# A change to a kernel

A Trainium2 kernel in raw Bass. Each change is traced through the code before it is run; then its result is given, and at the end why.

## The inputs

From the reference program:

~~~python
kernel_name = 'mk_gnn_ffn_d1_gnn_r8_3ebd99'
~~~

The reference program's inputs, by name, type and shape:

~~~text
x: float32 [6250, 256]
src: int32 [206250]
dst: int32 [206250]
edge_weight: float32 [206250]
L0_gnn_W6: float32 [256, 256]
L0_gnn_b6: float32 [256]
L0_gnn_W7: float32 [256, 256]
L0_gnn_b7: float32 [256]
L0_gnn_Wp: float32 [256, 256]
L0_gnn_bp: float32 [256]
L0_ffn_gamma: float32 [256]
L0_ffn_beta: float32 [256]
L0_ffn_Wr: float32 [256, 8]
L0_ffn_br: float32 [8]
L0_ffn_W1: float32 [8, 256, 512]
L0_ffn_b1: float32 [8, 512]
L0_ffn_W2: float32 [8, 512, 256]
L0_ffn_b2: float32 [8, 256]
~~~

## The kernel

This version passes the check below. Parts that the changes do not touch are left out, as marked.

~~~python
from contextlib import ExitStack
import concourse.bass as bass
from concourse import mybir
F32 = mybir.dt.float32
BF16 = mybir.dt.bfloat16
I32 = mybir.dt.int32
U32 = mybir.dt.uint32
ALU = mybir.AluOpType
ACT = mybir.ActivationFunctionType
AX_X = mybir.AxisListType.X
RMAX = bass.bass_isa.ReduceOp.max
P = 128
# ... lines 13 to 17 left out
GROWS = 64
# ... lines 19 to 21 left out
X_LOADS = 5
STATS_FROM = 3
PT = 2
# ... lines 25 to 27 left out
CHUNKS = 24
CT = 30
DT = CHUNKS * CT
TW = 7
LOOP_GROUPS = 96
STEP_FROM = 3
GROUP_AT = [7 * s + 2 for s in range(GPI)]
# ... lines 35 to 46 stand in the diff
def ceil_div(a, b):
    return -(-a // b)
class Links:
    def __init__(self, eng, sem):
        self.eng, self.sem, self.base, self.n = eng, sem, 0, 0
    def at(self, base):
        self.base, self.n = base, 0
        return self
    def __call__(self, ins, wait=None):
# ... lines 56 to 61 left out
def gnn_moe_kernel(nc, A):
    x, src, dst, ew = A["x"], A["src"], A["dst"], A["edge_weight"]
    out = A["out"]
    N, D = A["n_nodes"], x.shape[1]
    E8 = src.shape[1]
    NG = A["n_groups"]
    NE = A["n_experts"]
    H = A["hidden"]
    KD = D // P
    HC = H // P
    NIT = E8 // (TG * GPI)
    FULL, REM = NG // GPI, NG % GPI
    NPAIR = ceil_div(N, PT * P)
    NB = NPAIR * PT
    XB_ALL = ceil_div(N, P)
# ... lines 77 to 79 left out
    ROW = D + 1
    LAST = N - (NPAIR - 1) * PT * P
    AWID = P + TW
    KEYS = XB_ALL * TW
    MID = KEYS // 2
    G0 = DT // TG
    L1_GROUPS = NG - G0
    TAIL = L1_GROUPS - LOOP_GROUPS
    ZROWS = NB * P + P
# ... lines 89 to 92 left out
    XB = NB // X_LOADS
    with ExitStack() as ctx:
        def sb(name, shape, dt=F32):
            return ctx.enter_context(nc.sbuf_tensor(name, shape, dt))
        def sem(name):
            return ctx.enter_context(nc.semaphore(name))
        def sems(name, n):
            return [sem(f"{name}{i}") for i in range(n)]
        table = [nc.dram_tensor(f"table{i}", (XB_ALL * P, ROW), F32, kind="Internal").ap() for i in range(2)]
        zsum = [nc.dram_tensor(f"zsum{i}", (ZROWS, ROW), F32, kind="Internal").ap() for i in range(2)]
# ... lines 103 to 109 stand in the diff
        src_i = sb("src_i", [P, E8], I32)
# ... lines 111 to 121 left out
        off_i = sb("off_i", [P, DT], I32)
# ... lines 123 to 127 left out
        iota_b = sb("iota_b", [P, P], BF16)
        iota_key = sb("iota_key", [P, KEYS + 1], BF16)
        row_f = sb("row_f", [P, 1])
        ident = sb("ident", [P, P])
        zrow = sb("zrow", [P, 2, PT, ROW])
# ... lines 133 to 139 stand in the diff
        ones_b = sb("ones_b", [P, P], BF16)
        next_of = sb("next_of", [P, NE])
# ... lines 142 to 147 left out
        sd_col = sb("sd_col", [P, NB])
        rs_out = sb("rs_out", [P, NB])
# ... lines 150 to 156 left out
        GAT_W = RING * TG * ROW
# ... lines 158 to 162 left out
        XP_W = XB_ALL * ROW
# ... lines 164 to 166 left out
        arena = sb("arena", [P, GAT_W + OHK_W + PART_W + CM_W + OHL_W + OHG_W + XP_W + A_W + SC_W])
        o_ohk = GAT_W
# ... lines 169 to 173 left out
        o_a = o_xp + XP_W
        o_sc = o_a + A_W
        def area(first, words):
            return arena[:, first:first + words]
# ... lines 178 to 183 left out
        xp = area(o_xp, XP_W).rearrange("p (h n) -> p h n", h=XB_ALL)
# ... lines 185 to 213 left out
        dif = area(o_a + E8, 2 * E8)
# ... lines 215 to 220 stand in the diff
                n = 1
# ... lines 222 to 229 left out
                    return a.rearrange("p (a b c) -> p a b c", a=shape[0], b=shape[1])
# ... lines 231 to 237 stand in the diff
        b2s = l2(D)[0:NE, :]
# ... lines 239 to 252 left out
        wsel = l2(PT, 2, NE)
# ... lines 254 to 271 stand in the diff
        n_blk_i = moe(NE).bitcast(I32)
# ... lines 273 to 276 left out
        first_f = moe(P)
# ... lines 278 to 284 stand in the diff
        di_bc = slow(WIN)
# ... lines 286 to 291 left out
        bank = [ctx.enter_context(nc.psum_tensor(f"bank{i}", [P, 512], F32)) for i in range(8)]
        def split(ap, a):
            return ap.rearrange("p (a n) -> p a n", a=a)
# ... lines 295 to 297 left out
        ps_b = [bank[i][:, 0:KEYS] for i in (3, 4)]
# ... lines 299 to 305 stand in the diff
        ps_b2 = split(bank[3][:, :], PT)
        ps_lg = split(bank[7][:, 0:PT * NE], PT)
# ... lines 308 to 314 stand in the diff
        src_in, w_in, x_in, consts_in, late_in = (sem(n) for n in ("src_in", "w_in", "x_in", "consts_in", "late_in"))
        zero_made, l2_consts_in = sem("zero_made"), sem("l2_consts_in")
# ... lines 317 to 322 stand in the diff
        do_closed, clamp_made, root_made, xp_scaled = (
            sem(n) for n in ("do_closed", "clamp_made", "root_made", "xp_scaled"))
        stats_made, rows_summed, f_links = (sem(n) for n in ("stats_made", "rows_summed", "f_links"))
        f_norm, f_T, f_xT, f_mm, f_feat = (sem(n) for n in ("f_norm", "f_T", "f_xT", "f_mm", "f_feat"))
        table_in = sems("table_in", 2)
        onehot_made, parts_made, built, added = (sem(n) for n in ("onehot_made", "parts_made", "built", "added"))
        zeroed, chunk_stored = sem("zeroed"), sem("chunk_stored")
# ... lines 330 to 334 left out
        zs_ready, z_mm, zc_ready = sem("zs_ready"), sem("z_mm"), sem("zc_ready")
        z_stored = sems("z_stored", 2)
        z_in = [sems(f"z_in{L}_", 2) for L in range(2)]
        din_made, din_root, din_links = sem("din_made"), sem("din_root"), sem("din_links")
        zr_made, T_mm, h_ready = sems("zr_made", 2), sems("T_mm", 2), sems("h_ready", 2)
        p_mm, p_out, p_stored = sem("p_mm"), sem("p_out"), sem("p_stored")
        xb_in, proj_mm, ln_links, x1_ready, u_ready, z_ready, zT_mm, zT_ready = (
            sem(n) for n in ("xb_in", "proj_mm", "ln_links", "x1_ready", "u_ready", "z_ready", "zT_mm", "zT_ready"))
        lg_mm, router_links, delta_ready, tanh_ready, wf_ready, wT_mm, wT_ready = (
# ... lines 344 to 353 stand in the diff
            sem(n) for n in ("xe_T", "xe_ready", "h_mm", "gelu_done", "y_mm", "y_ready"))
        out_stored = sem("out_stored")
        slow_first, slow_links, pass_moved = sem("slow_first"), sem("slow_links"), sem("pass_moved")
        win_s, win_mm, win_done, di_made = (sem(n) for n in ("win_s", "win_mm", "win_done", "di_made"))
        e_in, e_t, e_root, e_s, e_mm, pass_mm, pass_out, pass_stored = (
            sem(n) for n in ("e_in", "e_t", "e_root", "e_s", "e_mm", "pass_mm", "pass_out", "pass_stored"))
        do_in_table, idx_in = sem("do_in_table"), sem("idx_in")
        e_gathered, rows_stored = sem("e_gathered"), sem("rows_stored")
# ... lines 362 to 365 left out
        LOADED = 10
# ... lines 367 to 375 left out
        def pair_rows(t, b):
            return t[bass.ds(b * (PT * P), PT * P), :].rearrange("(t p) n -> p t n", p=P)
        PAIRS_FROM = STATS_FROM + X_LOADS
        ONES = 2 * (FULL - PAIRS_FROM) - NPAIR
        NORM_SLOT, XT_SLOT, PRODUCT_SLOT, FEAT_SLOT = (0, 3), (3, 6), (2, 5), (5, 7)
        assert 0 <= ONES
        def degree_iterations(eng, f, between=None):
# ... lines 383 to 390 left out
            def twos(it):
                first = it * 2 - (2 * PAIRS_FROM + ONES)
# ... lines 393 to 396 left out
        def wait_apart(eng, sem_, value):
            if not isinstance(value, int):
                eng.compute_val(value)
            eng.wait_ge(iota_made, 3)
            eng.wait_ge(sem_, value)
# ... lines 402 to 441 left out
        def pair_starts():
            slot, starts = 0, []
            for b in sorted(range(NPAIR), key=lambda b: (pair_from(b), b)):
                slot = max(slot, pair_from(b))
# ... lines 446 to 448 left out
        STARTS = pair_starts()
        SLOTS = STARTS[-1][0] + PAIR_SLOTS
        STAGES_AT = [[(i, b, n - slot) for i, (slot, b) in enumerate(STARTS) if 0 <= n - slot < PAIR_SLOTS]
# ... lines 452 to 460 stand in the diff
                exp_i[0:1, first:last], [eng.engine], min_val=0, max_val=NE - 1,
                skip_runtime_bounds_check_because="exp_i is clamped to 0..7 where it is made")
            return dict(zip(range(first, last), of))
        def experts_at(eng, j, first, last, of):
            if j == first or j == WHOLE or (j - first) % LOADED == 0:
                return experts_from(eng, max(j - 1, 0), min(j + LOADED, last, WHOLE if j < WHOLE else BLOCKS))
# ... lines 467 to 474 stand in the diff
                f(n, c if c < CHUNKS else None, j, n if n < L1_GROUPS else None, STAGES_AT[n])
# ... lines 476 to 478 left out
        def _(sp):
            sp.dma_start(src_i[:, :], src).then_inc(src_in, 16)
            sp.dma_start(w_sb[:, :], ew).then_inc(w_in, 16)
            for i in range(X_LOADS):
                rows = x[i * XB * P:(i + 1) * XB * P, :].rearrange("(t p) n -> p t n", p=P)
                sp.wait_ge(dve_setup, 1)
                sp.dma_start(x_all[:, i * XB:(i + 1) * XB], rows).then_inc(x_in, 16)
# ... lines 486 to 489 left out
            zero_rows = zrow[:, 0, 0, :]
            def zero_fill(L, first):
                sp.dma_start(zsum[L][first, :], zero_rows).then_inc(z_stored[L], 16)
            sp.wait_ge(zero_made, 1)
# ... lines 494 to 499 stand in the diff
                      (prev_l[0:1, 1:], dst[P - 1:P, 0:end])],
# ... lines 501 to 506 left out
            for i, loads in enumerate(again):
                sp.wait_ge(f_norm, ceil_div((i + 1) * E8, PT * D))
                for t, a in loads:
                    sp.dma_start(t, a).then_inc(late_in, 16)
            for i in range(TABLE0_PARTS):
                first, last = i * XB, min((i + 1) * XB, XB_ALL)
# ... lines 513 to 515 left out
            def store_group(L, n):
                m = L * L1_GROUPS + n
                base = sp.value_load(bg_i[0:1, G0 + n:G0 + n + 1], min_val=0, max_val=ZROWS - GROWS)
# ... lines 519 to 523 left out
            def store_rows(L, c):
                base = chunk_base(c)
# ... lines 526 to 547 left out
            def store_table(b):
                sp.wait_ge(p_out, b + 1)
                if isinstance(b, int) and b == NPAIR - 1:
                    sp.dma_start(table[1][b * PT * P:, :], xp[:, XB_ALL - 1]).then_inc(p_stored, 16)
                else:
                    sp.dma_start(pair_rows(table[1], b), xp[:, bass.ds(b * PT, PT)]).then_inc(p_stored, 16)
# ... lines 554 to 558 left out
                    sp.dma_start(t, a).then_inc(l2_consts_in, 16)
# ... lines 560 to 578 stand in the diff
                for L in range(2):
# ... lines 580 to 615 left out
                def layer2_slot(n, c, j, g, stages):
                    for i, b, s in stages:
# ... lines 618 to 621 left out
                        else:
                            sp.wait_ge(z_stored[1], 16 * (ZERO_FILLS[1] + min(n, L1_GROUPS)))
                            if b in MERGED_PAIRS:
                                sp.wait_ge(zd_stored[1], 16 * CHUNKS)
# ... lines 626 to 632 left out
                        store_group(1, g)
# ... lines 634 to 646 stand in the diff
                for L in range(2):
# ... lines 648 to 661 left out
                    with sp.Fori(0, NPASS) as w:
# ... lines 663 to 667 left out
                        sp.dma_start(zsum[L][bass.ds(w * WIN, WIN), :], zk[0:WIN, :]).then_inc(pass_stored, 16)
# ... lines 669 to 675 left out
                load_l2_consts()
# ... lines 677 to 698 stand in the diff
            sp.dma_start(out[0:whole, :].rearrange("(a r) n -> a (r n)", a=PARTS_OUT),
                         acc[0:whole, :].rearrange("(a r) n -> a (r n)", a=PARTS_OUT)).then_inc(out_stored, 16)
            sp.dma_start(out[whole:N, :], acc[whole:N, :]).then_inc(out_stored, 16)
            sp.wait_ge(out_stored, 32)
        @block.gpsimd
        def _(pool):
# ... lines 705 to 710 stand in the diff
            def gathers(L, n):
# ... lines 712 to 715 left out
                for j in range(TG):
                    col = (G0 + n) * TG + j
# ... lines 718 to 729 stand in the diff
                pool.wait_ge(y_ready, j + 1)
                if j and (j >= WHOLE or j % 2 == 0):
# ... lines 732 to 738 stand in the diff
                pool.wait_ge(src_in, 16)
                pool.wait_ge(table_in[0], 16 * TABLE0_PARTS)
                for n in range(L1_GROUPS):
                    gathers(0, n)
# ... lines 743 to 758 stand in the diff
                    pool.wait_ge(src_in, 16)
                    def one(g):
                        wait_apart(pool, idx_in, (g + L * GALL) * 16 + 16)
                        for j in range(TG):
                            pool.indirect_dma_start(gat[:, 0, j, :], None, table[L],
                                                    bass.IndirectOffsetOnAxis(ap=idx[:, j:j + 1], axis=0)
# ... lines 765 to 777 stand in the diff
            dve.memset(zrow[:, 0, 0, :], 0.0).then_inc(zero_made, 1)
            dve.memset(zc[:], 0.0)
# ... lines 780 to 797 stand in the diff
            step(dve.tensor_single_scalar(src_hi_i, src_i[:, :], 7, op=ALU.logical_shift_right))
# ... lines 799 to 810 left out
            def rsqrt_of(link, var):
                v, y, a, b = (rv[:, i, 0:var.shape[-1]] for i in range(4))
                half = rvi[:, 0:var.shape[-1]]
# ... lines 814 to 888 left out
# ... lines 889 to 900 stand in the diff
# ... lines 901 to 1030 left out
            def residual_and_norms(i, slot, sent_pairs):
# ... lines 1032 to 1039 left out
                normalize(xs, x1, norm_of(ln, x1)).then_inc(u_ready, 1)
# ... lines 1041 to 1047 stand in the diff
            def by_choice(ap):
                return ap.rearrange("p t k e -> p (t k) e")
            def router(i, b, slot):
# ... lines 1051 to 1067 left out
                route(dve.tensor_scalar(wtop[:, :, 0], dlt[:, 1, :], 0.5, 0.5, ALU.mult, ALU.add))
# ... lines 1069 to 1075 stand in the diff
                link = Links(dve, mask_links)
                first = float((NPAIR - 1) * PT * P)
                link(dve.tensor_scalar(valid, tok[:, NB - PT:NB], float(N), None, ALU.is_lt))
                link(dve.tensor_scalar(trash, tok[:, NB - PT:NB], TRASH - first, None, ALU.add))
                link(dve.scalar_tensor_tensor(out=idx_f[:, :, 0], in0=trash, scalar=-1.0, in1=valid, op0=ALU.mult,
                                              op1=ALU.mult))
# ... lines 1082 to 1088 stand in the diff
                dve.wait_ge(wT_mm, i + 1)
                place(dve.tensor_tensor(pos, ps_rank[:, 0:PT], bc_mid(next_of[:, :], PT), ALU.add), wait_apart)
                dve.tensor_tensor(next_of[:, :], next_of[:, :], ps_rank[:, PT], ALU.add)
                place(dve.tensor_tensor(chosen, chosen, pos.unsqueeze(2).broadcast_to([P, PT, 2, NE]), ALU.mult))
# ... lines 1093 to 1099 stand in the diff
            def pair_stage(i, b, s, slot, turn, sent_pairs):
                if s == 0:
                    scale_pair(1, b, i, slot, turn, i, False)
                if s == 1:
                    residual_and_norms(i, slot, sent_pairs)
                if s == 2:
                    router(i, b, slot)
# ... lines 1107 to 1112 stand in the diff
                if n == 4 * CHUNKS:
# ... lines 1114 to 1118 left out
                for i, b, s in stages:
# ... lines 1120 to 1133 stand in the diff
                link(dve.tensor_copy(n_blk_i, n_blk))
# ... lines 1135 to 1148 left out
                link(dve.scalar_tensor_tensor(out=first_f[:, 0:n], in0=at, scalar=float(P), in1=first_f[:, 0:n],
# ... lines 1150 to 1156 stand in the diff
                    link(dve.tensor_scalar(taken, taken, float(n), 0.0, ALU.add, ALU.max))
# ... lines 1158 to 1165 left out
            def block_weights(j, e):
                if j >= W1_RING:
                    dve.wait_ge(h_mm, j - W1_RING + 1)
                dve.tensor_copy(w1_e[:, j % W1_RING].rearrange("p k h -> p (k h)"),
                                w1_sb[:, bass.ds(e, 1)].rearrange("p a n -> p (a n)")).then_inc(w1_made, 1)
            def weights_ready():
                dve.wait_ge(w1_in, 16 * NE)
            def experts(first, last):
                of = None
                for j in range(first, last):
                    of = experts_at(dve, j, first, last, of)
                    block_weights(j, of[j])
            def weights_at(n):
                js = blocks_at(n)
                experts(js[0] + (2 if js[0] else 0), js[-1] + 3)
            def slow_layer(L):
                first, link, E_STEPS = Links(dve, slow_first), Links(dve, slow_links), 8
# ... lines 1183 to 1260 left out
            with dve.Else():
# ... lines 1262 to 1268 left out
                slow_layer(0)
# ... lines 1270 to 1286 stand in the diff
                r, n = s % RING, it * GPI + s
# ... lines 1288 to 1458 left out
            for s in range(REM):
# ... lines 1460 to 1465 stand in the diff
                for c in range(2):
# ... lines 1467 to 1532 left out
        def _(pe):
# ... lines 1534 to 1594 left out
                last.then_inc(z_mm, 1)
# ... lines 1596 to 1601 stand in the diff
                                            ident[:, :])
# ... lines 1603 to 1645 left out
            def second_bias(i):
                pe.wait_ge(wT_ready, i + 1)
                pe.wait_ge(x1_ready, i + 1)
# ... lines 1649 to 1654 stand in the diff
                if s == 2:
# ... lines 1656 to 1661 stand in the diff
                if s == 2:
                    logits(i)
                if s == 3:
                    second_bias(i)
            def layer2_slot(n, c, j, g, stages):
# ... lines 1667 to 1681 left out
                for i, _, s in stages[:1]:
                    stage_last(i, s)
# ... lines 1684 to 1689 stand in the diff
                if n == L1_GROUPS:
                    pe.wait_ge(zs_ready, 2 * L1_GROUPS)
                    pe.wait_ge(zc_ready, 2 * L1_GROUPS)
                    pe.wait_ge(zcd_ready[1], CHUNKS)
# ... lines 1694 to 1699 left out
                for i, _, s in stages[-1:]:
                    stage_first(i, i % 2, s)
# ... lines 1702 to 1707 stand in the diff
                    pe.wait_ge(xe_ready, j)
# ... lines 1709 to 1754 left out
            with pe.If(bad < 1):
# ... lines 1756 to 1782 left out
                    tail_pair(b)
# ... lines 1784 to 1789 stand in the diff
                for L in range(2):
# ... lines 1791 to 1810 left out
                    if L == 0:
                        with pe.Fori(0, NPAIR) as b:
# ... lines 1813 to 1822 stand in the diff
                for j in range(FRONT):
                    of = experts_at(pe, j, 0, FRONT, of)
                    block_step(j, of)
            of = None
            for j in range(FRONT, BLOCKS):
                of = experts_at(pe, j, FRONT, BLOCKS, of)
                block_step(j, of)
            block_down(BLOCKS - 1, of[BLOCKS - 1])
def kernel(**inputs):
# ... lines 1832 to 1837 left out
    ne, _, h = a["L0_ffn_W1"].shape
# ... lines 1839 to 1847 left out
    xp = np.zeros((rows, d), a["x"].dtype)
# ... lines 1849 to 1866 left out
    aps.update(n_nodes=n, n_groups=n_groups, n_experts=ne, hidden=h)
# ... lines 1868 to 1870 left out
~~~

## The check

Each version is built for the chip and then run in the instruction-level simulator with its race detector on. The run must end, and the outputs must be finite and agree with the reference within bounds. A version can fail by a data race, a semaphore race, a deadlock, NaN or inf, wrong values, a read of memory that it has not written, or a refusal by the build. The simulator fills memory that was never written with NaN and refuses most reads of bytes that still belong to an earlier tile.

## Change 1, to the kernel above

~~~diff
--- before.py
+++ after.py
@@ -35,12 +35,11 @@
 COMBINE_AFTER = 3
 EARLY_PAIRS, LOOP_PAIRS, TAIL_FROM = 9, 22, 4
 MERGED_PAIRS = 10, 11
-PAIR_SLOTS, PAIR_EVERY = 4, 3
+PAIR_SLOTS, PAIR_EVERY = 6, 3
 CAP = 6400
-PAY = 265
-XB_RING, W1_RING = 5, 4
-BLOCKS, LATE_PAIRS, PER_SLOT, FILL_FROM = 105, 2, 2, 40
-SEND_LAG = 5
+PAY = 264
+XB_RING, W1_RING, AHEAD = 8, 4, 6
+BLOCKS, LATE_PAIRS, PER_SLOT = 105, 2, 2
 PARTS_OUT = 16
 TINY_EW = 2.0 ** -15
 HUGE_EW = 2.0 ** 40
@@ -103,7 +102,8 @@
         rows_of = nc.dram_tensor("rows_of", (GALL * P, TG * ROW), F32, kind="Internal").ap()
         chunks = nc.dram_tensor("chunks", (CHUNKS * P, XB_ALL * AWID), F32, kind="Internal").ap()
         FILL, TRASH = NE * CAP, NE * CAP + P
-        sorted_x = nc.dram_tensor("sorted_x", (TRASH + PT * P, PAY), F32, kind="Internal").ap()
+        PLACES, LAST_ROWS = NE * CAP // P, NB * P - P
+        rows_x = nc.dram_tensor("rows_x", (NB * P, PAY), F32, kind="Internal").ap()
         acc = nc.dram_tensor("acc", (NB * P, D), F32, kind="Internal").ap()
         w_sb = sb("w_sb", [P, E8])
         rel = sb("rel", [P, E8])
@@ -133,7 +133,8 @@
         zr_all = sb("zr_all", [P, 2 * PT * D])
         zr = zr_all[:, :].rearrange("p (a t n) -> p a t n", a=2, t=PT)
         hT = sb("hT", [P, KD, PT * P])
-        pay0 = sb("pay0", [P, PAY])
+        iota_col = sb("iota_col", [P, PLACES], BF16)
+        no_part = sb("no_part", [1, P], BF16)[:, :]
         tok_i = sb("tok_i", [P, NB], I32)
         tok = sb("tok", [P, NB])
         tri = sb("tri", [P, P], BF16)
@@ -215,6 +216,7 @@
         iota_i = area(o_a, P).bitcast(I32)
         row_i = area(o_a + P, 1).bitcast(I32)
         key_i = area(o_a + 2 * P, KEYS).bitcast(I32)
+        col_n = area(o_a + 2 * P + KEYS, PLACES).bitcast(I32)
         def taker(first, last):
             at = [first]
             def take(*shape):
@@ -231,7 +233,6 @@
                 return a
             return take
         zx = taker(o_ohk, o_cm)(2, PT, PAY)
-        zx_i = area(o_ohk, 2 * PT * PAY).bitcast(I32).rearrange("p (a t n) -> p a t n", a=2, t=PT)
         l2 = taker(o_sc, o_sc + SC_W)
         wp = l2(KD, D)
         wr = l2(KD, NE)
@@ -254,18 +255,27 @@
         either = l2(PT * NE // 2).bitcast(BF16).rearrange("p (t e) -> p t e", t=PT)
         pos = l2(PT, NE)
         idx_f = l2(PT, 2)
-        idx_i = l2(2, PT, 2).bitcast(I32)
+        idx_i = l2(PT, 2).bitcast(I32)
+        col_i = l2(PT, 2).bitcast(I32)
+        lo_i = l2(PT, 2).bitcast(I32)
+        col_f = l2(PT, 2)
+        lo_t = l2(PT, 2)
+        tile_part = l2(PT)
+        row_part = l2(PT, 2)
+        oh_col = off_i[:, 0:PLACES].bitcast(BF16).rearrange("p (k n) -> p k n", k=2)
+        oh_part = off_i[:, PLACES:PLACES + 2 * P].bitcast(BF16).rearrange("p (k i n) -> p k i n", k=2, i=2)
         valid = l2(PT)
         trash = l2(PT)
         moe = taker(o_xp, o_sc)
         w1_sb = moe(NE, KD * H)
         w2_sb = moe(NE, HC * D)
         o_w1e = o_xp + NE * (KD * H + HC * D)
-        o_xe = o_w1e + W1_RING * KD * H + 2 * HC * P
         w1_e = moe(W1_RING, KD, H)
         hs = moe(2, HC, P)
         xe = moe(XB_RING, PAY)
-        row_e = area(o_xe, XB_RING * PAY).bitcast(I32).rearrange("p (r n) -> p r n", r=XB_RING)[:, :, PAY - 1:PAY]
+        row_e = moe(BLOCKS).bitcast(I32)
+        listed = moe(PLACES + 1).bitcast(I32)
+        last_row = moe(1)
         xeT = moe(2, KD, P)
         ye = moe(2, D)
         n_blk = moe(NE)
@@ -278,7 +288,6 @@
         exp_f = moe(P)
         first_i = moe(P).bitcast(I32)
         exp_i = moe(P).bitcast(I32)
-        fill_i = moe(NE).bitcast(I32)
         slow = taker(o_a + 6 * E8, o_sc)
         wbase = slow(1)
         relw = slow(TG)
@@ -299,7 +308,7 @@
         ps_ap = bank[2][:, 0:ROW]
         ps_seg = bank[0][:, 0:ROW]
         ps_z = bank[1][0:GROWS, 0:ROW]
-        ps_T = split(bank[6][:, :], KD)
+        ps_T = split(bank[4][:, :], KD)
         ps_f = split(bank[7][:, :], PT)
         ps_proj = split(bank[3][:, :], PT)
         ps_zT = split(bank[4][:, :], KD)
@@ -308,7 +317,8 @@
         ps_wT = split(bank[7][0:NE, P:(1 + PT) * P], PT)
         ps_rank = split(bank[4][:, 0:(PT + 1) * NE], PT + 1)
         ps_xe = split(bank[0][:, 0:KD * P], KD)
-        ps_h = [split(bank[i][:, :], HC) for i in (2, 5)]
+        ps_h = [split(bank[i][:, :], HC) for i in (2, 6)]
+        ps_list = bank[5][:, 0:PLACES]
         ps_y = bank[1][:, 0:D]
         ps_win = bank[5][:, 0:WIN]
         ps_pass = bank[0][0:WIN, 0:ROW]
@@ -317,6 +327,7 @@
         iota_made, dve_setup, src_made = sem("iota_made"), sem("dve_setup"), sem("src_made")
         part_made, rest_made = sem("part_made"), sem("rest_made")
         bad_made, bad_shared, setup_done = sem("bad_made"), sem("bad_shared"), sem("setup_done")
+        scale_made = sem("scale_made")
         scalars_made, late_used = sem("scalars_made"), sem("late_used")
         hi_ready, oh_made = sem("hi_ready"), sem("oh_made")
         squares_ready, act_lo_ready, deg_free = sem("squares_ready"), sem("act_lo_ready"), sem("deg_free")
@@ -344,10 +355,12 @@
             sem(n) for n in ("lg_mm", "router_links", "delta_ready", "tanh_ready", "wf_ready", "wT_mm", "wT_ready"))
         b2_mm, acc_ready, acc_stored, place_links, placed, mask_links = (
             sem(n) for n in ("b2_mm", "acc_ready", "acc_stored", "place_links", "placed", "mask_links"))
-        sent = sem("sent")
+        rows_zeroed = sem("rows_zeroed")
+        x_stored, hot_ready, list_mm = sem("x_stored"), sem("hot_ready"), sem("list_mm")
+        list_closed, list_copied, last_row_made = sem("list_closed"), sem("list_copied"), sem("last_row_made")
         w1_in, w2_in = sem("w1_in"), sem("w2_in")
-        count_links, counted, pay0_made, filled = (
-            sem(n) for n in ("count_links", "counted", "pay0_made", "filled"))
+        count_links, counted, row_made = (
+            sem(n) for n in ("count_links", "counted", "row_made"))
         xe_in = sems("xe_in", XB_RING)
         w1_made, y_added = sem("w1_made"), sems("y_added", 2)
         xe_T, xe_ready, h_mm, gelu_done, y_mm, y_ready = (
@@ -452,9 +465,9 @@
                      for n in range(SLOTS)]
         WHOLE = 2 * ceil_div((NPAIR - LATE_PAIRS) * PT * P * 2 - NE * (2 * P - 1), 2 * P)
         FRONT = PER_SLOT * (SLOTS - L1_GROUPS)
-        LISTED_AT = STARTS[NPAIR - LATE_PAIRS - 1][0] + PAIR_SLOTS - 1
-        assert STARTS[-1][1] == NPAIR - 1 and LISTED_AT + 2 * SEND_LAG - PAIR_SLOTS - 2 < L1_GROUPS + 1
-        assert 4 * CHUNKS < LISTED_AT and FRONT + XB_RING < FILL_FROM and FILL_FROM + NE < WHOLE
+        LISTED_AT = STARTS[NPAIR - LATE_PAIRS - 1][0] + 3
+        COPIED_AT = LISTED_AT + 3
+        assert [b for _, b in STARTS[-LATE_PAIRS:]] == list(range(NPAIR - LATE_PAIRS, NPAIR)) and 4 * CHUNKS < LISTED_AT and COPIED_AT < L1_GROUPS and WHOLE % 2 == 0
         def experts_from(eng, first, last):
             eng.wait_ge(counted, 1 if last <= WHOLE else 2)
             _, of = nc.values_load_multi_w_load_instructions(
@@ -467,8 +480,6 @@
             return of
         def blocks_at(n):
             return range(PER_SLOT * (n - L1_GROUPS), PER_SLOT * (n - L1_GROUPS + 1)) if n >= L1_GROUPS else range(0)
-        SENDS_AT = [[(i, n - slot - SEND_LAG) for i, (slot, b) in enumerate(STARTS) if n - slot - SEND_LAG in (0, 1)]
-                    for n in range(SLOTS + SEND_LAG)]
         def layer2_slots(f):
             for n in range(SLOTS):
                 c, j = n // 4, n % 4
@@ -494,6 +505,9 @@
             for L in range(2):
                 for i in range(TAIL_FILLS):
                     zero_fill(L, slice(ZROWS - (i + 1) * P, ZROWS - i * P))
+            for t in range(NB - LATE_PAIRS * PT, NB):
+                sp.dma_start(rows_x[t * P:(t + 1) * P, 0:ROW], zero_rows).then_inc(rows_zeroed, 16)
+                sp.dma_start(rows_x[t * P:(t + 1) * P, ROW:], zero_rows[:, 0:PAY - ROW]).then_inc(rows_zeroed, 16)
             end, bulk = E8 - 1, P - 16
             again = ([(dst_l, dst)],
                      [(prev_l[1:bulk + 1, :], dst[0:bulk, :]), (prev_l[bulk + 1:P, :], dst[bulk:P - 1, :]),
@@ -560,19 +574,13 @@
             def load_x(i, b):
                 sp.wait_ge(x1_ready, i)
                 sp.dma_start(xin, pair_rows(x, b)).then_inc(xb_in, 16)
+            def store_x(i, b, slot):
+                sp.wait_ge(wf_ready, i + 1)
+                sp.wait_ge(rows_zeroed, 16 * 2 * PT * LATE_PAIRS)
+                sp.dma_start(pair_rows(rows_x, b), zx[:, slot]).then_inc(x_stored, 16)
             def store_acc(i, b):
                 sp.wait_ge(acc_ready, i + 1)
                 sp.dma_start(pair_rows(acc, b), xs).then_inc(acc_stored, 16)
-            def load_block(j):
-                first = sp.value_load(first_i[0:1, j:j + 1], min_val=0, max_val=FILL)
-                if j >= XB_RING:
-                    sp.wait_ge(y_added[(j - XB_RING) % 2], 16 * ((j - XB_RING) // 2 + 1))
-                sp.dma_start(xe[:, j % XB_RING], sorted_x[bass.ds(first, P), :]).then_inc(xe_in[j % XB_RING], 16)
-            def first_blocks():
-                sp.wait_ge(counted, 1)
-                sp.wait_ge(sent, 16 * 2 * PT * (NPAIR - LATE_PAIRS))
-                for j in range(XB_RING):
-                    load_block(j)
             bad = flag(sp)
             with sp.If(bad < 1):
                 base = chunk_base(CHUNKS - 1)
@@ -634,13 +642,9 @@
                     if n == 4 * CHUNKS - 1:
                         merge_rows(1)
                         store_rows(1, CHUNKS - 1)
-                    if n == L1_GROUPS:
-                        first_blocks()
-                    for j in blocks_at(n):
-                        if j >= PER_SLOT:
-                            load_block(j - PER_SLOT + XB_RING)
                     for i, b, s in stages:
-                        if s == PAIR_SLOTS - 1:
+                        if s == 3:
+                            store_x(i, b, i % 2)
                             store_acc(i, b)
                 layer2_slots(layer2_slot)
             with sp.Else():
@@ -677,22 +681,8 @@
                 with sp.Fori(0, NPAIR) as b:
                     load_pair(1, b, 0, b, b)
                     load_x(b, b)
+                    store_x(b, b, 0)
                     store_acc(b, b)
-                first_blocks()
-                for j in range(PER_SLOT, FRONT):
-                    load_block(j - PER_SLOT + XB_RING)
-            for j in range(FRONT - PER_SLOT + XB_RING, BLOCKS):
-                if j == FILL_FROM:
-                    sp.wait_ge(sent, 16 * 2 * PT * NPAIR)
-                    sp.wait_ge(pay0_made, 1)
-                    sp.wait_ge(counted, 2)
-                    sp.dma_start(sorted_x[FILL:FILL + P, :], pay0[:, :]).then_inc(filled, 16)
-                if FILL_FROM <= j < FILL_FROM + NE:
-                    end = sp.value_load(fill_i[0:1, j - FILL_FROM:j - FILL_FROM + 1], min_val=0, max_val=FILL)
-                    sp.dma_start(sorted_x[bass.ds(end, P), :], pay0[:, :]).then_inc(filled, 16)
-                if j == WHOLE:
-                    sp.wait_ge(filled, 16 * (1 + NE))
-                load_block(j)
             for i in range(2):
                 sp.wait_ge(y_added[i], 16 * ((BLOCKS + 1 - i) // 2))
             whole = N // PARTS_OUT * PARTS_OUT
@@ -705,6 +695,7 @@
             pool.iota(iota_i, pattern=[[1, P]], base=0, channel_multiplier=0).then_inc(iota_made, 1)
             pool.iota(row_i, pattern=[[0, 1]], base=0, channel_multiplier=1).then_inc(iota_made, 1)
             pool.iota(tok_i[:, :], pattern=[[P, NB]], base=0, channel_multiplier=1).then_inc(iota_made, 1)
+            pool.iota(col_n, pattern=[[1, PLACES]], base=-(PLACES // 2), channel_multiplier=0).then_inc(iota_made, 1)
             pool.iota(key_i, pattern=[[1, KEYS]], base=-MID, channel_multiplier=0).then_inc(iota_made, 1)
             pool.wait_ge(bad_made, 1)
             pool.partition_all_reduce(bad_all[:, :], bad_f[:, 7:8], P, RMAX).then_inc(bad_shared, 1)
@@ -718,12 +709,15 @@
                     pool.indirect_dma_start(gat[:, r, j, :], None, table[L],
                                             bass.IndirectOffsetOnAxis(ap=src_i[:, col:col + 1], axis=0)
                                             ).then_inc(gathered[r], 16)
-            def send(i, slot, q):
-                wait_apart(pool, placed, i + 1)
-                if q == 0 or not isinstance(i, int) or i == NPAIR - 1:
-                    wait_apart(pool, sent, (i * (2 * PT) + q) * 16)
-                pool.indirect_dma_start(sorted_x, bass.IndirectOffsetOnAxis(
-                    ap=idx_i[:, slot, q // 2, q % 2:q % 2 + 1], axis=0), zx[:, slot, q // 2, :], None).then_inc(sent, 16)
+            def take_block(j):
+                if j in (0, WHOLE):
+                    pool.wait_ge(x_stored, 16 * (NPAIR if j else NPAIR - LATE_PAIRS))
+                pool.wait_ge(row_made, j + 1)
+                if j >= XB_RING:
+                    pool.wait_ge(y_ready, j - XB_RING + 1)
+                pool.indirect_dma_start(xe[:, j % XB_RING], None, rows_x,
+                                        bass.IndirectOffsetOnAxis(ap=row_e[:, j:j + 1], axis=0)
+                                        ).then_inc(xe_in[j % XB_RING], 16)
             def add_block(j):
                 if j in (0, WHOLE):
                     pool.wait_ge(acc_stored, 16 * (NPAIR if j else NPAIR - LATE_PAIRS))
@@ -732,7 +726,7 @@
                     for i in range(2):
                         if (j + 1 - i) // 2:
                             pool.wait_ge(y_added[i], 16 * ((j + 1 - i) // 2))
-                pool.indirect_dma_start(acc, bass.IndirectOffsetOnAxis(ap=row_e[:, j % XB_RING], axis=0),
+                pool.indirect_dma_start(acc, bass.IndirectOffsetOnAxis(ap=row_e[:, j:j + 1], axis=0),
                                         ye[:, j % 2], None, compute_op=ALU.add).then_inc(y_added[j % 2], 16)
             bad = flag(pool)
             with pool.If(bad < 1):
@@ -743,16 +737,6 @@
                 pool.wait_ge(p_stored, 16 * NPAIR)
                 for n in range(L1_GROUPS):
                     gathers(1, n)
-                    for i, half in SENDS_AT[n]:
-                        for q in range(half * PT, half * PT + PT):
-                            send(i, i % 2, q)
-                for n in range(L1_GROUPS, SLOTS):
-                    for j in blocks_at(n):
-                        add_block(j)
-                    for i, _, s in STAGES_AT[n]:
-                        if s == PAIR_SLOTS - 1:
-                            for q in range(2 * PT):
-                                send(i, i % 2, q)
             with pool.Else():
                 for L in range(2):
                     pool.wait_ge(do_in_table, 16 * (L + 1))
@@ -765,13 +749,17 @@
                                                     ).then_inc(e_gathered, 16)
                     with pool.Fori(0, GALL) as g:
                         one(g)
-                with pool.Fori(0, NPAIR) as b:
-                    for q in range(2 * PT):
-                        send(b, 0, q)
-                for j in range(FRONT):
-                    add_block(j)
-            for j in range(FRONT, BLOCKS):
+            for j in range(AHEAD):
+                take_block(j)
+            for j in range(BLOCKS):
                 add_block(j)
+                if j >= WHOLE:
+                    ahead = (j + AHEAD,)
+                else:
+                    ahead = (j + AHEAD - 1, j + AHEAD) if j % 2 else ()
+                for a in ahead:
+                    if a < BLOCKS:
+                        take_block(a)
         @block.vector
         def _(dve):
             step = Links(dve, dve_setup)
@@ -780,18 +768,18 @@
             dve.memset(zcd[:], 0.0)
             dve.memset(eps[:, :], 1e-12)
             dve.memset(zero[:, :], 0.0)
-            dve.memset(pay0[:, :], 0.0)
             dve.memset(ones_b[:, :], 1.0)
+            dve.memset(no_part, 0.0)
             dve.memset(bad_f[:, :], 0.0)
-            dve.wait_ge(iota_made, 4)
+            dve.wait_ge(iota_made, 5)
             dve.tensor_copy(iota_f[:, :], iota_i)
             dve.tensor_copy(iota_b[:, :], iota_i)
             dve.tensor_copy(iota_key[:, 0:KEYS], key_i)
+            dve.tensor_copy(iota_col[:, :], col_n)
             step(dve.tensor_copy(row_f[:, :], row_i))
             dve.tensor_copy(tok[:, :], tok_i[:, :])
             dve.tensor_scalar(next_of[:, :], iota_f[:, 0:NE], float(CAP), None, ALU.mult)
             dve.tensor_scalar(tri[:, :], iota_f[:, :], row_f[:, 0:1], None, ALU.is_gt)
-            dve.tensor_scalar(pay0[:, PAY - 1:PAY].bitcast(I32), row_f[:, :], float(N), None, ALU.add).then_inc(pay0_made, 1)
             step(dve.tensor_scalar(ident[:, :], iota_f[:, :], row_f[:, 0:1], None, ALU.is_equal))
             dve.tensor_copy(iota_rep, bc_in(iota_f[:, :], TI))
             dve.wait_ge(src_in, 16)
@@ -889,12 +877,7 @@
             step(dve.tensor_reduce(do_col[:, :], ps_do.rearrange("p (i h) -> p h i", i=3), AX_X, ALU.add))
             dve.tensor_scalar(sd_col[:, :], do_col[:, :], 0.5, None, ALU.max).then_inc(clamp_made, 1)
             dve.wait_ge(root_made, 1)
-            step(dve.reciprocal(rs_out[:, :], sd_col[:, :]))
-            dve.wait_ge(f_feat, NPAIR)
-            for h in range(XB_ALL):
-                last = dve.tensor_scalar(xp[:, h, 0:D], xp[:, h, 0:D], rs_out[:, h:h + 1], None, ALU.mult)
-                if h % XB == XB - 1 or h == XB_ALL - 1:
-                    last.then_inc(xp_scaled, 1)
+            dve.reciprocal(rs_out[:, :], sd_col[:, :]).then_inc(scale_made, 1)
             dve.wait_ge(late_in, 16 * N_LATE)
             dve.memset(prev_l[0:1, 0:1], -1)
             by_q = dst_l.rearrange("p (q t) -> p q t", t=TQ)
@@ -1041,7 +1024,7 @@
                 dve.wait_ge(u_ready, i + 1)
                 y = norm_of(ln, xs)
                 if sent_pairs is not None:
-                    wait_apart(dve, sent, sent_pairs * (16 * 2 * PT))
+                    wait_apart(dve, x_stored, sent_pairs * 16)
                 normalize(zx[:, slot, :, 0:D], xs, y).then_inc(z_ready, 1)
             ROUTER_STEPS = 9
             route = Links(dve, router_links)
@@ -1069,7 +1052,6 @@
                 route(dve.tensor_scalar(wtop[:, :, 1], dlt[:, 1, :], -0.5, 0.5, ALU.mult, ALU.add))
                 route(dve.tensor_tensor(by_choice(wsel), by_choice(chosen),
                                         bc_in(wtop.rearrange("p t k -> p (t k)"), NE), ALU.mult))
-                dve.tensor_copy(zx_i[:, slot, :, PAY - 1], tok[:, bass.ds(b * PT, PT)])
                 route(dve.tensor_tensor(zx[:, slot, :, D:D + NE], wsel[:, :, 0, :], wsel[:, :, 1, :], ALU.add))
                 dve.tensor_copy(dlt[:, 0, 0:1], dlt[:, 1, 0:1]).then_inc(wf_ready, 1)
             def mask_rows():
@@ -1082,7 +1064,7 @@
                 link(dve.tensor_tensor(trash, trash, idx_f[:, :, 0], ALU.add))
                 both = chosen.rearrange("p t k e -> p t (k e)")
                 link(dve.tensor_tensor(both, both, bc_in(valid, 2 * NE), ALU.mult))
-            PLACE_STEPS = 3
+            PLACE_STEPS = 7
             place = Links(dve, place_links)
             def places(i, b, slot):
                 place.at(i * PLACE_STEPS)
@@ -1093,7 +1075,44 @@
                 place(dve.tensor_reduce(idx_f.rearrange("p t k -> p (t k)"), by_choice(chosen), AX_X, ALU.add))
                 if isinstance(b, int) and b == NPAIR - 1:
                     place(dve.tensor_tensor(idx_f, idx_f, trash.unsqueeze(2).broadcast_to([P, PT, 2]), ALU.add))
-                dve.tensor_copy(idx_i[:, slot], idx_f).then_inc(placed, 1)
+                place(dve.tensor_copy(idx_i, idx_f))
+                dve.tensor_single_scalar(col_i, idx_i, 7, op=ALU.logical_shift_right)
+                place(dve.tensor_single_scalar(lo_i, idx_i, P - 1, op=ALU.bitwise_and))
+                dve.tensor_scalar(col_f, col_i, float(-(PLACES // 2)), None, ALU.add)
+                place(dve.tensor_copy(lo_t, lo_i))
+                dve.tensor_scalar(row_part, lo_t, -1.0, row_f[:, 0:1], ALU.mult, ALU.add)
+                place(dve.tensor_scalar(tile_part, tok[:, bass.ds(b * PT, PT)], row_f[:, 0:1], float(-LAST_ROWS),
+                                        ALU.subtract, ALU.add))
+                dve.tensor_copy(next_of[:, 0:1], next_of[:, 0:1]).then_inc(placed, 1)
+            def one_hots(i, t):
+                wait_apart(dve, list_mm, i * 2 + t)
+                for k in range(2):
+                    dve.tensor_scalar(oh_col[:, k], iota_col[:, :], col_f[:, t, k:k + 1], None, ALU.is_equal)
+                    dve.tensor_scalar(oh_part[:, k, 0], iota_b[:, :], lo_t[:, t, k:k + 1], tile_part[:, t:t + 1],
+                                      ALU.is_equal, ALU.mult)
+                    last = dve.tensor_scalar(oh_part[:, k, 1], iota_b[:, :], lo_t[:, t, k:k + 1],
+                                             row_part[:, t, k:k + 1], ALU.is_equal, ALU.mult)
+                last.then_inc(hot_ready, 1)
+            def copy_list():
+                dve.tensor_scalar(last_row, row_f[:, :], float(LAST_ROWS), None, ALU.add).then_inc(last_row_made, 1)
+                dve.wait_ge(last_row_made, 1)
+                dve.tensor_copy(listed[:, PLACES:], last_row)
+                dve.wait_ge(list_closed, 1)
+                dve.tensor_scalar(listed[:, 0:PLACES], ps_list, last_row[:, 0:1], None, ALU.add).then_inc(list_copied, 1)
+                dve.wait_ge(list_copied, 1)
+            def complete_list():
+                dve.wait_ge(row_made, WHOLE)
+                dve.wait_ge(list_closed, 2)
+                dve.tensor_tensor(listed[:, 0:PLACES], listed[:, 0:PLACES], ps_list, ALU.add).then_inc(list_copied, 1)
+                dve.wait_ge(list_copied, 2)
+            def block_rows(first, last):
+                for f in range(first, last, LOADED):
+                    n = min(LOADED, last - f)
+                    _, of = nc.values_load_multi_w_load_instructions(
+                        first_i[0:1, f:f + n], [mybir.EngineType.DVE], min_val=0, max_val=PLACES,
+                        skip_runtime_bounds_check_because="first_i is clamped to the last column where it is made")
+                    for j in range(n):
+                        dve.tensor_copy(row_e[:, f + j:f + j + 1], listed[:, bass.ds(of[j], 1)]).then_inc(row_made, 1)
             def first_output(i):
                 dve.wait_ge(b2_mm, i + 1)
                 dve.tensor_tensor(xs, x1, ps_b2, ALU.add).then_inc(acc_ready, 1)
@@ -1107,6 +1126,8 @@
                 if s == 3:
                     places(i, b, slot)
                     first_output(i)
+                if s >= 4:
+                    one_hots(i, s - 4)
             def layer2_slot(n, c, j, g, stages):
                 if n + 1 < L1_GROUPS:
                     next_matrix(1, n + 1)
@@ -1120,14 +1141,19 @@
                     pair_stage(i, b, s, i % 2, i // 2, i - 1 if i > 1 else None)
                 if n == LISTED_AT:
                     list_whole()
+                if n == COPIED_AT:
+                    dve.wait_ge(counted, 1)
+                    copy_list()
+                    block_rows(0, 2 * LOADED)
+                if n >= L1_GROUPS:
+                    js = blocks_at(n)
+                    block_rows(js[0] + 2 * LOADED, js[-1] + 2 * LOADED + 1)
             def block_table(first, n, scratch, link):
                 whole = first == 0
                 passed, jumps = (area(scratch[i], NE * n).rearrange("p (e j) -> p e j", e=NE) for i in range(2))
                 at = iota_f[:, 0:n]
                 if whole:
                     link(dve.tensor_scalar(list_from, iota_f[:, 0:NE + 1], float(CAP), None, ALU.mult))
-                else:
-                    dve.tensor_copy(fill_i, next_of[:, :])
                 link(dve.tensor_tensor(n_blk, next_of[:, :], list_from[:, 0:NE], ALU.subtract))
                 if not whole:
                     link(dve.tensor_scalar(n_blk, n_blk, float(P - 1), None, ALU.add))
@@ -1150,7 +1176,7 @@
                                               op0=ALU.mult, op1=ALU.add))
                 link(dve.tensor_scalar(first_f[:, 0:n], first_f[:, 0:n], list_from[:, 0:1], None, ALU.add))
                 dve.tensor_scalar(exp_i[:, first:first + n], exp_f[:, 0:n], float(NE - 1), None, ALU.min)
-                dve.tensor_scalar(first_i[:, first:first + n], first_f[:, 0:n], float(FILL), None, ALU.min
+                dve.tensor_scalar(first_i[:, first:first + n], first_f[:, 0:n], float(FILL), 1.0 / P, ALU.min, ALU.mult
                                   ).then_inc(counted, 1)
                 if whole:
                     link(dve.scalar_tensor_tensor(out=taken, in0=ends, scalar=-1.0, in1=n_blk, op0=ALU.mult, op1=ALU.add))
@@ -1270,17 +1296,30 @@
                 with dve.Fori(0, NPAIR) as b:
                     scale_pair(0, b, b, 0, b, b, True)
                 slow_layer(1)
-                with dve.Fori(0, NPAIR - 1) as b:
+                with dve.Fori(0, NPAIR - LATE_PAIRS) as b:
                     for s in range(PAIR_SLOTS):
                         pair_stage(b, b, s, 0, b, b)
-                for s in range(PAIR_SLOTS):
-                    pair_stage(NPAIR - 1, NPAIR - 1, s, 0, NPAIR - 1, NPAIR - 1)
                 list_whole()
+                copy_list()
+                for i in range(NPAIR - LATE_PAIRS, NPAIR):
+                    for s in range(PAIR_SLOTS):
+                        pair_stage(i, i, s, 0, i, i)
+                dve.wait_ge(counted, 1)
+                block_rows(0, FRONT + 2 * LOADED)
                 weights_ready()
                 experts(0, FRONT + 2)
             list_rest()
             dve.wait_ge(counted, 2)
-            experts(FRONT + 2, BLOCKS)
+            made, of = FRONT + 2 * LOADED, None
+            for j in range(FRONT + 2, BLOCKS):
+                of = experts_at(dve, j, FRONT + 2, BLOCKS, of)
+                block_weights(j, of[j])
+                if made < BLOCKS and j + 2 * LOADED > made:
+                    last = min(made + LOADED, WHOLE if made < WHOLE else BLOCKS)
+                    if made == WHOLE:
+                        complete_list()
+                    block_rows(made, last)
+                    made = last
         @block.scalar
         def _(act):
             def act_one_hots(it, s):
@@ -1460,6 +1499,11 @@
                 act_one_hots(FULL, s)
             act.wait_ge(clamp_made, 1)
             act.activation(sd_col[:, :], sd_col[:, :], ACT.Sqrt).then_inc(root_made, 1)
+            act.wait_ge(scale_made, 1)
+            for h in range(XB_ALL):
+                last = act.activation(xp[:, h, 0:D], xp[:, h, 0:D], ACT.Copy, scale=rs_out[:, h:h + 1])
+                if h % XB == XB - 1 or h == XB_ALL - 1:
+                    last.then_inc(xp_scaled, 1)
             bad = flag(act)
             with act.If(bad < 1):
                 act.wait_ge(late_used, 1)
@@ -1596,6 +1640,8 @@
             def pair_T(L, b, slot):
                 pe.wait_ge(zr_made[L], b + 1)
                 pe.wait_ge(h_ready[L], b)
+                if L:
+                    pe.wait_ge(placed, b)
                 for t in range(PT):
                     for k in range(KD):
                         last = pe.transpose(ps_T[:, k, t * P:(t + 1) * P], zr[:, slot, t, k * P:(k + 1) * P],
@@ -1649,6 +1695,19 @@
                 for t in range(PT):
                     last = pe.matmul(ps_b2[:, t], wT[:, t], b2s, start=True, stop=True)
                 last.then_inc(b2_mm, 1)
+            def open_list():
+                pe.matmul(ps_list, no_part, iota_col[0:1, :], start=True, stop=False)
+            def close_list():
+                pe.matmul(ps_list, no_part, iota_col[0:1, :], start=False, stop=True).then_inc(list_closed, 1)
+            def reopen_list():
+                pe.wait_ge(list_copied, 1)
+                open_list()
+            def list_tile(i, t):
+                wait_apart(pe, hot_ready, i * 2 + t + 1)
+                for k in range(2):
+                    for part in range(2):
+                        last = pe.matmul(ps_list, oh_part[:, k, part], oh_col[:, k], start=False, stop=False)
+                last.then_inc(list_mm, 1)
             def stage_first(i, slot, s):
                 if s == 0:
                     pair_T(1, i, slot)
@@ -1656,6 +1715,8 @@
                     normed_T(i, slot)
                 if s == 3:
                     ranks(i, slot)
+                if s >= 4:
+                    list_tile(i, s - 4)
             def stage_last(i, s):
                 if s == 0:
                     project(i, 1, wp, ps_proj)
@@ -1684,6 +1745,9 @@
                 for i, _, s in stages[1:]:
                     stage_first(i, i % 2, s)
                     stage_last(i, s)
+                if n == COPIED_AT - 1:
+                    close_list()
+                    reopen_list()
             def tail_slot(n, stages):
                 first, second = blocks_at(n)
                 of = experts_from(pe, max(first - 1, 0), second + 1)
@@ -1702,6 +1766,8 @@
                 block_step(second, of)
                 for i, _, s in stages[-1:]:
                     stage_last(i, s)
+                if n == SLOTS - 1:
+                    close_list()
             def block_T(j):
                 pe.wait_ge(xe_in[j % XB_RING], 16 * (j // XB_RING) + 16)
                 if j:
@@ -1784,6 +1850,7 @@
                 project(NPAIR - 1, 0, w7, ps_f)
                 pe.wait_ge(p_out, NPAIR)
                 pe.wait_ge(l2_consts_in, 16 * N_L2)
+                open_list()
                 layer2_slots(layer2_slot)
             with pe.Else():
                 pe.wait_ge(late_used, 3)
@@ -1813,10 +1880,18 @@
                             pair_T(0, b, 0)
                             project(b, 0, w7, ps_f)
                 pe.wait_ge(l2_consts_in, 16 * N_L2)
-                with pe.Fori(0, NPAIR) as b:
+                open_list()
+                with pe.Fori(0, NPAIR - LATE_PAIRS) as b:
                     for s in range(PAIR_SLOTS):
                         stage_first(b, 0, s)
                         stage_last(b, s)
+                close_list()
+                reopen_list()
+                for i in range(NPAIR - LATE_PAIRS, NPAIR):
+                    for s in range(PAIR_SLOTS):
+                        stage_first(i, 0, s)
+                        stage_last(i, s)
+                close_list()
                 pe.wait_ge(w2_in, 16 * NE)
                 block_T(0)
                 of = None
~~~

### Trace

1. The diff in order.
- Constants: `PAIR_SLOTS` 4→6, `PAY` 265→264, `XB_RING` 5→8, new `AHEAD` 6.
- DRAM: `sorted_x` is replaced by `rows_x`.
- SBUF: adds `iota_col`, `no_part`, `listed`, `row_e`, `last_row`. `oh_col` and `oh_part` alias `off_i`. `col_n` is scratch.
- PSUM: `ps_T` moves bank 6→4, `ps_h` takes 2 and 6, `ps_list` takes 5.
- Semaphores: `scale_made`, `rows_zeroed`, `x_stored`, `hot_ready`, `list_mm`, `list_closed`, `list_copied`, `last_row_made` and `row_made` come in. `sent`, `filled` and `pay0_made` go.
- SP: zeroes late rows, `store_x` per pair, block loads removed.
- Pool: fifth iota, `take_block` gathers, lookahead in the final loop.
- DVE: `places` extended, `one_hots`, `copy_list`, `complete_list`, `block_rows`.
- ACT: takes over the scaling of `xp`.
- PE: `open_list`, `list_tile`, `close_list`, `reopen_list`, and a `placed` wait in `pair_T`.

2. Sizes. With eight experts (the clamp comment says 0..7), `PLACES` = 8*6400/128 = 400. `ps_list` takes 1600 of 2048 bytes. `oh_col` takes 400 words and `oh_part` 256, so 656 of the 720 words of `off_i`. `listed` has 401 columns and `first_i` at most 51200/128 = 400, in bounds. The payload is D+NE = 264 with ROW = D+1, and the second zero fill covers the remaining seven columns.

3. Is the list arithmetic exact in bf16? `iota_col` runs -200..199. `tile_part` is a multiple of 128 with a small quotient, and `row_part` lies in -127..127. All fit in eight significant bits. At partition lo the sum is (128t-LAST_ROWS)+(row-lo)+(lo+LAST_ROWS) = 128t+row. Trash places start at column 401 and match nothing. This closes with the right row number.

4. Unlisted places hold LAST_ROWS+p. Can that be a real row? The old `pay0` put N+p into `acc`, which has NB*P rows, and `store_table` writes a single last tile from `xp[:, XB_ALL - 1]`, so XB_ALL = NB-1 and N ≤ LAST_ROWS. Padding additions land beyond the output. Each block uses one column, so its indices are distinct, as the Trainium skill's DMA page requires for accumulating scatters.

5. Accumulation in bank 5. `open_list` has start=True over all 400 columns with a zero operand, and later tiles have start=False. The Trainium skill on PSUM says that the first flag clears the bank and later matmuls add where bits are set. No other printed matmul targets bank 5 between `open_list` and `close_list`; `ps_win` belongs to the slow layers before it. The DVE read waits for `list_closed`, and `reopen_list` waits for `list_copied`. No collision.

6. Can `reopen_list` deadlock? PE issues it at the end of slot COPIED_AT-1. DVE issues `copy_list` at the end of slot COPIED_AT, after that slot's `pair_stage` calls. Let S be the start of the last pair before the late ones: LISTED_AT = S+3, COPIED_AT = S+6. If a pair were at stage 3 there, `places` waits `wT_mm` and `first_output` waits `b2_mm`, whose PE work is in slot COPIED_AT behind the reopen. Stage 2 would wait on logits likewise. A late pair starting at S+3 or S+4 would close the cycle. Starts use `max(slot, pair_from(b))`, and `pair_from` and the increment are left out. The last late pair needs the last groups and COPIED_AT < L1_GROUPS, so a later start is plausible. The danger remains open on unseen lines.

7. `ps_T` shares bank 4 with `ps_zT` and `ps_rank`. In layer 2, `pair_T` waits for `h_ready[L]` ≥ b and `placed` ≥ b. DVE increments `placed` after its `ps_rank` read for pair b-1, and that rank work follows the use of `ps_zT`. At spacing 3, pair b-1 at stage 3 comes first in the stage order on both engines, so the new wait is satisfiable.

8. One-hot buffer reuse. `one_hots` waits `list_mm` ≥ 2i+t, so the previous tile's four matmuls are complete. PE waits `hot_ready` ≥ 2i+t+1. `col_f`, `lo_t` and the parts are read at stages 4 and 5. The next pair's `places` comes at its stage 3, three slots on if starts are three apart, that is stage 6 of this pair. Safe, since `places` waits `wT_mm`, and PE issues that work behind the `list_tile` calls that waited `hot_ready` for those reads. The readers of `off_i` are left out, so whether one is still live in layer 2 cannot be decided.

9. `x_stored`. DVE waits 16(i-1) before rewriting a slot, while the store of pair i-1 may already be issued. Could its partial increments stand for those of pair i-2? The skill's DMA page says that completion is not FIFO per issuing engine, so on the chip they could, unless a chain of waits orders the second store behind the first. Both stores leave the SP queue, about three slots apart. The first pool wait, 16(NPAIR-2), has the same shape. In the removed code each pair's sends began after a wait on `sent` that covered the earlier pairs; `store_x` has no such wait of its own. This is a possible semaphore race, dependent on how such increments overlap.

10. Expert gather. `take_block(j)` waits `row_made` j+1 and, from j=8, `y_ready` j-7. At j=0, `add_block(0)` issues after six takes. Odd j=1 adds blocks 6 and 7, and j=3 adds 8 and 9: block 8 needs `y_ready` 1 and block 9 needs 2, already needed by the adds. Weights in `xe` are read before `y_ready`. At WHOLE, taken in the iteration of an odd j, `row_made` depends on `complete_list`, which waits for `list_closed` 2 from the end of PE's front. Nothing there waits for late pool work beyond available lookahead. `row_e` has its own column per block, so the scatter reads stable indices.

11. Rows read. Late tiles are zeroed and each `store_x` waits rows_zeroed 16*2*2*2 = 128, matching eight DMAs. Full early blocks name only early rows, and late blocks wait for all stores. No unwritten row is named.

12. ACT scaling. The DVE wait for `f_feat` is gone. That DVE waited suggests the producer was ACT, earlier on its own queue; the producer lines are left out. `scale_made` orders `rs_out` before its ACT read. Iota count 5 matches five iotas.

13. Weighing. No printed line makes a failure certain. The riskiest places are the slot COPIED_AT dependence and the `x_stored` count shared by the SP stores; the bank 4 reuse closes with `pe.wait_ge(placed, b)`. The forecast is a pass, with a semaphore race or a deadlock as the main alternatives.

Verdict before the run: it passes the check (chance of passing: 60 in 100).

### Result

The version passed the check. It also gave the right result on a Trainium2 chip.

## Why change 1 passed

A near version failed with a data race:

~~~text
RaceCondition: Single-core race (core 0)
WRITE(arena) without proper synchronization with prior op READ(arena) which is DVE instruction #7486, but this WRITE is only synchronized with DVE instructions through #7483.
Prior Instruction I-32963 : DVE TensorCopy out=[dt.int32@arena_set+33584:[[39315, 128], [1, 1]]] in=[dt.int32@arena_set:R[DVE_tmp_32968][[39315, 128], [1, 1]]]  update:S[row_made]++1
Current Instruction I-33022 : DVE TensorTensor wait:S[list_closed]>=2 out=[dt.int32@arena_set+33613:[[39315, 128], [1, 400]]] in=[dt.int32@arena_set+33613:[[39315, 128], [1, 400]], dt.float32@bank5_set:[[512, 128], [1, 400]]] op=AluOpType.add  update:S[list_copied]++1
~~~

From that version to this one:

~~~diff
--- before.py
+++ after.py
@@ -103,5 +103,5 @@
         chunks = nc.dram_tensor("chunks", (CHUNKS * P, XB_ALL * AWID), F32, kind="Internal").ap()
         FILL, TRASH = NE * CAP, NE * CAP + P
-        PLACES, LAST_ROWS = NE * CAP // P, XB_ALL * P - P
+        PLACES, LAST_ROWS = NE * CAP // P, NB * P - P
         rows_x = nc.dram_tensor("rows_x", (NB * P, PAY), F32, kind="Internal").ap()
         acc = nc.dram_tensor("acc", (NB * P, D), F32, kind="Internal").ap()
@@ -1102,4 +1102,5 @@
                 dve.wait_ge(list_copied, 1)
             def complete_list():
+                dve.wait_ge(row_made, WHOLE)
                 dve.wait_ge(list_closed, 2)
                 dve.tensor_tensor(listed[:, 0:PLACES], listed[:, 0:PLACES], ps_list, ALU.add).then_inc(list_copied, 1)
~~~

The fragile place is the list reused in place. `block_rows` reads `listed` through a register offset in `dve.tensor_copy(row_e[:, f + j:f + j + 1], listed[:, bass.ds(of[j], 1)])`. `complete_list` then rewrites the first 400 columns of `listed`. The line that keeps it right is `dve.wait_ge(row_made, WHOLE)`. Each copy increments `row_made` once and the batches are capped at `WHOLE`, so at `made == WHOLE` exactly WHOLE copies have been issued and the wait covers all of them.

The near version lacks that line. It also had `LAST_ROWS` as `XB_ALL * P - P`, which changes the row numbers put in the list but not which bytes of `listed` these two instructions touch, so it plays no part in the reported race. The message names the pair: a DVE TensorCopy that increments `row_made` (I-32963, #7486) and the TensorTensor waiting only on `list_closed` (I-33022), which was synchronized with DVE only through #7483. `row_e` has 105 columns directly before `listed`, so the copy wrote offset 33584 - (33613 - 105) = 76 and read `listed` through a register. `list_closed` is raised by PE and says nothing about these reads.

The deciding rule comes from the message: program order on DVE did not count as order between a read and a later overwrite. The Trainium skill's VectorE page says that the DRAIN does not make a same-engine read-after-write safe and names a semaphore as one remedy; it does not measure this write-after-read. Whether the near version gives wrong data on the chip: not run.

The trace in hindsight. The forecast was right. Steps 3, 5, 7 and 11 carry most of the pass: exact bf16 terms, one opening of bank 5 per list, `pe.wait_ge(placed, b)`, and 8 fills of 16 making 128. Step 10 came near the deciding place, naming `complete_list` and `list_closed`, but never asked what orders the earlier copies out of `listed` before the overwrite, so the real risk went untested. Step 6's cycle rested on the left-out start rule, and the finished run settles that it does not close. Steps 8 and 12 left readers of `off_i` and the `f_feat` producer to unseen or guessed lines; the race detector found neither. Step 9's shared `x_stored` count is still in the passing version, and the race detector reported no semaphore race on it.

To carry over. When a change rewrites in place a table that earlier instructions of the same DVE queue read through register offsets, check for a wait that proves those readers complete (here their own count, `row_made`) or an explicit drain before the overwrite, apart from the wait for the new data.
